# A change to a kernel

A Trainium2 kernel in raw Bass. Each change is traced through the code before it is run; then its result is given, and at the end why.

## The inputs

The reference program's inputs, by name, type and shape:

~~~text
x: float32 [4, 256, 256]
ctx_2048: float32 [4, 64, 256]
mask_BxS2_ik0: int32 [4, 64]
mask_Bx1xSxS2_ff0: float32 [4, 1, 256, 64]
mask_BxS2_bf1: bool [4, 64]
L0_xattn_q_w: float32 [256, 256]
L0_xattn_q_b: float32 [256]
L0_xattn_kv_w: float32 [256, 512]
L0_xattn_kv_b: float32 [512]
L0_xattn_out_w: float32 [256, 256]
L0_xattn_out_b: float32 [256]
L0_xattn_postnorm_w: float32 [256]
L0_xattn_mlp_w1: float32 [256, 1024]
L0_xattn_mlp_b1: float32 [1024]
L0_xattn_mlp_w2: float32 [1024, 256]
L0_xattn_mlp_b2: float32 [256]
L1_xattn_Wq: float32 [256, 256]
L1_xattn_bq: float32 [256]
L1_xattn_Wk: float32 [256, 64]
L1_xattn_bk: float32 [64]
L1_xattn_Wv: float32 [256, 64]
L1_xattn_bv: float32 [64]
L1_xattn_Wo: float32 [256, 256]
L1_xattn_bo: float32 [256]
L1_xattn_gamma: float32 [256]
L1_xattn_beta: float32 [256]
L2_xattn_ln1_scale: float32 [256]
L2_xattn_ln1_offset: float32 [256]
L2_xattn_wq1: float32 [256, 2048]
L2_xattn_bq1: float32 [2048]
L2_xattn_wk1: float32 [256, 2048]
L2_xattn_bk1: float32 [2048]
L2_xattn_wv1: float32 [256, 2048]
L2_xattn_bv1: float32 [2048]
L2_xattn_wo1: float32 [2048, 256]
L2_xattn_bo1: float32 [256]
L2_xattn_bias_k1: float32 [1, 1, 16, 128]
L2_xattn_bias_v1: float32 [1, 1, 16, 128]
L2_xattn_ln2_scale: float32 [256]
L2_xattn_ln2_offset: float32 [256]
L2_xattn_wq2: float32 [256, 2048]
L2_xattn_bq2: float32 [2048]
L2_xattn_wk2: float32 [256, 2048]
L2_xattn_bk2: float32 [2048]
L2_xattn_wv2: float32 [256, 2048]
L2_xattn_bv2: float32 [2048]
L2_xattn_wo2: float32 [2048, 256]
L2_xattn_bo2: float32 [256]
L2_xattn_bias_k2: float32 [1, 1, 16, 128]
L2_xattn_bias_v2: float32 [1, 1, 16, 128]
L2_xattn_ln_mlp_scale: float32 [256]
L2_xattn_ln_mlp_offset: float32 [256]
L2_xattn_w_fc1: float32 [256, 1024]
L2_xattn_b_fc1: float32 [1024]
L2_xattn_w_fc2: float32 [1024, 256]
L2_xattn_b_fc2: float32 [256]
L3_xattn_ln1_w: float32 [256]
L3_xattn_ln1_b: float32 [256]
L3_xattn_q_w: float32 [256, 256]
L3_xattn_q_b: float32 [256]
L3_xattn_k_w: float32 [256, 256]
L3_xattn_k_b: float32 [256]
L3_xattn_v_w: float32 [256, 256]
L3_xattn_v_b: float32 [256]
L3_xattn_cproj_w: float32 [256, 256]
L3_xattn_cproj_b: float32 [256]
L3_xattn_ln2_w: float32 [256]
L3_xattn_ln2_b: float32 [256]
L3_xattn_fc_w: float32 [256, 1024]
L3_xattn_fc_b: float32 [1024]
L3_xattn_proj_w: float32 [1024, 256]
L3_xattn_proj_b: float32 [256]
~~~

## The kernel

This version passes the check below. Parts that the changes do not touch are left out, as marked.

~~~python
from contextlib import ExitStack
import concourse.bass as bass
from concourse import mybir
P = 128
B, S, D, T = 4, 256, 256, 64
NQ = B * S // P
NC = D // P
F = 4 * D
NF = F // P
H2, DH2 = 16, 128
# ... lines 11 to 16 stand in the diff
ALU = mybir.AluOpType
ACT = mybir.ActivationFunctionType
AX = mybir.AxisListType.X
# ... lines 20 to 22 left out
COLUMNS = [
# ... lines 24 to 37 left out
        self.filled, self.drained = filled, drained
# ... lines 39 to 42 left out
    def take(self, key, drains=1, among=(0, 1, 2)):
        s = next(x for x in self.order if x in among)
        before = self.owed[s]
# ... lines 46 to 51 left out
    def slot(self, key):
        return self.tiles[key][0]
    def full(self, key):
        s, n, _ = self.tiles[key]
        return self.filled[s], n
    def empty(self, key):
        s, _, n = self.tiles[key]
        return self.drained[s], n
def build(nc, t, out):
    ctx = ExitStack()
    with ctx:
        def sb(name, shape, dt=F32):
            return ctx.enter_context(nc.sbuf_tensor(name, shape, dt))
        def sem(name):
            return ctx.enter_context(nc.semaphore(name))
        wide_ps = ctx.enter_context(nc.psum_tensor("wide_ps", [P, 3, 1024], F32))
        narrow_ps = ctx.enter_context(nc.psum_tensor("narrow_ps", [P, 2, 512], F32))
        wide = Ring([sem(f"wide{i}_filled") for i in range(3)], [sem(f"wide{i}_drained") for i in range(3)])
        narrow = Ring([sem(f"narrow{i}_filled") for i in range(2)], [sem(f"narrow{i}_drained") for i in range(2)])
        ident = sb("ident", [P, P])
# ... lines 72 to 89 stand in the diff
        mv = sb("mv", [P, NQ, 2])
        veps = sb("veps", [P, NQ])
        rstd = sb("rstd", [P, NQ])
        scoresb = sb("scoresb", [P, 3, 16 * 65])
# ... lines 94 to 98 left out
        probsbT = sb("probsbT", [16, 2, P])
        mx = sb("mx", [P, 3, 16])
        sums = sb("sums", [P, 3, 16])
# ... lines 102 to 107 stand in the diff
        headbuf = sb("headbuf", [P, 1568])
        heads = headbuf[:].rearrange("p (a n) -> p a n", a=2)
        kT2 = headbuf[:, 0:NC * KEYS0].rearrange("p (c n) -> p c n", c=NC)
# ... lines 111 to 113 left out
        w0 = wstream
# ... lines 115 to 122 left out
        v_w1 = wsmall[:, 640:768].rearrange("p (c n) -> p c n", c=NC)
        out_w1 = wsmall[:, 768:1280].rearrange("p (c n) -> p c n", c=NC)
        vpad1 = region[:, 0:8192].rearrange("p (b r n) -> p b r n", b=B, r=16)
        kbd1 = region[:, 8192:16384].rearrange("p (c b h k) -> p c b h k", c=NC, b=B, h=16)
        G = region[:, 0:NC * H2 * NK2].rearrange("p (c h k) -> p c h k", c=NC, h=H2)
        VW = region[:, 8224:8224 + 8192].rearrange("p (b r n) -> p b r n", b=B, r=8)
        cB = xq[:, 0:H2 * NK2].rearrange("p (h k) -> p h k", h=H2)
# ... lines 130 to 133 left out
        proj_w3 = wstream[:, 6144:8192].rearrange("p (c n) -> p c n", c=NF)
        w3 = [wsmall[:, i * 512:(i + 1) * 512].rearrange("p (c n) -> p c n", c=NC) for i in range(4)]
# ... lines 136 to 142 stand in the diff
        link_pool = sem("pool_step")
        cols_zeroed = sem("cols_zeroed")
        stat_ready = sem("stat_ready")
        rstd_ready = sem("rstd_ready")
        xn_ready = sem("xn_ready")
        x2_ready = sem("x2_ready")
        row_added = sem("row_added")
        vzero = sem("vpad_zeroed")
        kbd_ready = sem("kbd_ready")
        vpad_ready = sem("vpad_ready")
        wk_ready = sem("wk_replicated")
        ctxd_ready = sem("ctx_doubled")
        max_ready = sem("max_ready")
        shifted = sem("scores_shifted")
        exp_done = sem("exp_done")
# ... lines 158 to 170 stand in the diff
        def column(name, i=0):
            r = colrow[name][0] + i
            return col[:, r // P, r % P:r % P + 1]
        def row(name):
            i = ROWS.index(name)
            return rows[:, i, :]
        units0 = [(b, q, r) for b in range(B) for q in range(2) for r in range(8)]
        units1 = [(q, c) for q in range(NQ) for c in range(NC)]
        units2 = [(q,) for q in range(NQ)]
        units3 = [(q,) for q in range(NQ)]
        base = {}
# ... lines 182 to 194 stand in the diff
            return bass.AP(tensor=a.tensor, offset=a.offset, ap=[list(a.ap[0])] + [list(d) for d in dims])
        def colrange(name):
# ... lines 197 to 200 left out
        def _(pe):
            mm = nc.tensor.matmul
            def take_wide(key, drains=1, among=(0, 1, 2)):
                s, before = wide.take(key, drains, among)
                if before:
                    pe.wait_ge(wide.drained[s], before)
                return wide_ps[:, s, :], wide.filled[s]
            def take_narrow(key, drains=1):
                s, before = narrow.take(key, drains)
                if before:
                    pe.wait_ge(narrow.drained[s], before)
                return narrow_ps[:, s, :], narrow.filled[s]
# ... lines 213 to 223 left out
            def norm_turn(k):
                turn(("ln", k), xn, lambda q: pe.wait_ge(xn_ready, k * NQ + q + 1), 2)
# ... lines 226 to 252 left out
            def project(layer, q, w, aokeys):
                ps, filled = take_narrow(("proj", layer, q))
                for key in aokeys:
                    pe.wait_ge(*narrow.empty(key))
# ... lines 257 to 259 left out
            def turn_probs(u):
                ps, filled = take_wide(("T", u), among=TURNS)
                pe.wait_ge(prob_ready, probcount[u + 1])
                n = 5 if u < len(units0) else 8
# ... lines 264 to 275 stand in the diff
            ps, filled = take_wide("ctxT")
            for c in range(NC):
                for j in range(2):
# ... lines 279 to 284 stand in the diff
            pe.wait_ge(ctxd_ready, 1)
            def keys0(b):
                ps, filled = take_wide(("k0", b), 2)
# ... lines 288 to 336 left out
            for step in range(-3, n0 + 2):
# ... lines 338 to 343 left out
                if 0 <= step - 1 < n0:
                    values0(step - 1)
# ... lines 346 to 371 stand in the diff
                if i == 0:
                    pe.wait_ge(*wide.empty(("q", 1, 0)))
                    pe.wait_ge(*wide.empty(("q", 1, 1)))
                    pe.wait_ge(kbd_ready, 2 * B + 2)
# ... lines 376 to 406 left out
            def head_products2(a, h):
# ... lines 408 to 420 left out
                for kc in range(NC):
                    m = nc.tensor.transpose(ps[:, 512 + kc * P:512 + (kc + 1) * P], wq[:, kc, o:o + P], ident[:])
                m.then_inc(filled, 1)
# ... lines 424 to 429 stand in the diff
                    hb = heads[:, h % 2, :]
                    ps, filled = take_wide(("G", a, h))
                    pe.wait_ge(*wide.empty(("kvq", a, h)))
                    pe.wait_ge(bias_key, a * H2 + h + 1)
# ... lines 434 to 465 left out
            def attend2(a):
                u0 = base["2a" if a == 0 else "2b"]
                for h in range(H2):
                    pe.wait_ge(*wide.empty(("G", a, h)))
                for step in range(-3, NQ + 1):
                    if 0 <= step < NQ:
# ... lines 472 to 480 stand in the diff
                            m = nc.tensor.transpose(ps[0:16, P:2 * P], probsb[:, (u0 + step) % 2, :], ident[:])
                        m.then_inc(filled, 1)
                    if step >= 1:
                        q = step - 1
# ... lines 485 to 491 stand in the diff
                        for r in range(8):
                            mm(ps[:, 0:D], probsT[:, u % 2, r * P:(r + 1) * P], VW[:, q // 2, r, :],
                               start=r == 0, stop=False)
                        mm(ps[:, 0:D], probsbT[:, u % 2, :], vwb[:, :], start=False, stop=True).then_inc(filled, 1)
            precompute2(0)
# ... lines 497 to 509 stand in the diff
                ps, filled = take_wide(("S", base["3"] + q), among=SCORES)
                if q == 0:
                    pe.wait_ge(*wide.empty(("q", 3, 0)))
                    pe.wait_ge(*wide.empty(("q", 3, 1)))
                    pe.wait_ge(kbd_ready, 2 * B + 4)
# ... lines 515 to 542 left out
        def _(sp):
# ... lines 544 to 582 left out
            sp.dma_start(*halves(fc1_w2, t["L2_xattn_w_fc1"])).then_inc(load["mlp2"], 16)
            sp.dma_start(*halves(fc2_w2, t["L2_xattn_w_fc2"])).then_inc(load["mlp2"], 16)
            sp.wait_ge(*wide.full(("VW", 1, 7)))
            sp.dma_start(*halves(fc_w3, t["L3_xattn_fc_w"])).then_inc(load["mlp3"], 16)
            sp.dma_start(*halves(proj_w3, t["L3_xattn_proj_w"])).then_inc(load["mlp3"], 16)
            for q in range(NQ):
                sp.wait_ge(*narrow.empty(("down", 2, q)))
                sp.dma_start(out.rearrange("b (h p) d -> p (b h) d", p=P)[:, q, :], xB[:, q, :]).then_inc(stored, 16)
            sp.wait_ge(stored, 16 * NQ)
        @block.scalar
# ... lines 593 to 599 stand in the diff
                if name in ("L0_k_b", "L0_v_b"):
                    src = t["L0_xattn_kv_b"].rearrange("(r p two) -> two r p", r=2, two=2)[int(name == "L0_v_b")]
                    load_rows(name, src, apart=True)
                elif name in ("L1_bk", "L1_bv"):
                    r, _ = colrow[name]
                    for c in range(NC):
                        src = t[key].rearrange("(k d) -> k d", d=8)[4 * c:4 * c + 4].unsqueeze(1).broadcast_to([4, 4, 8]).unsqueeze(0)
                        act.dma_start(colraw[r % P + c:r % P + c + 1, r // P, :].rearrange("p (a b c) -> p a b c", a=4, b=4),
                                      src).then_inc(load["cols"], 16)
# ... lines 609 to 612 left out
            def evac(dst, src, ring, key, **kw):
                nc.scalar.activation(dst, src, ACT.Identity, **kw).then_inc(ring.drained[ring.slot(key)], 1)
# ... lines 615 to 619 left out
            def norm_turned(k, w, b):
                for half in range(2):
                    key = (("ln", k), half)
                    act.wait_ge(*wide.full(key))
                    for c in range(NC):
                        kw = {"scale": column(w, c)}
                        if b:
                            kw["bias"] = column(b, c)
                        evac(actT[:, c, half * 512:(half + 1) * 512],
                             wide_ps[:, wide.slot(key), c * 512:(c + 1) * 512], wide, key, **kw)
# ... lines 630 to 657 left out
            def exp0(u):
                key = ("S", u)
                act.wait_ge(max_ready, u + 1)
                if u >= 3:
                    act.wait_ge(prob_ready, probcount[u - 2])
                for i in range(2):
                    nc.scalar.activation(scoresb[:, u % 3, i * KEYS0:(i + 1) * KEYS0],
                                         wide_ps[:, wide.slot(key), i * 512:i * 512 + KEYS0], ACT.Exp,
                                         scale=1.0 / 16, bias=mx[:, u % 3, i:i + 1],
                                         accum_out=sums[:, u % 3, i:i + 1]).then_inc(wide.drained[wide.slot(key)], 1)
            def exp(u, n):
                act.wait_ge(shifted, shiftcount[u + 1])
                nc.scalar.activation(scoresb[:, u % 3, 0:n], scoresb[:, u % 3, 0:n], ACT.Exp).then_inc(exp_done, 1)
            def attended(layer, q, c, vb):
# ... lines 672 to 683 stand in the diff
            for step in range(-2, n0 + 2):
                if step - 2 >= 0 and units0[step - 2][2] % 4 == 3:
                    b, q, r = units0[step - 2]
                    attended(0, 2 * b + q, r // 4, "L0_v_b")
                if 0 <= step < n0:
                    probs_turned(step)
                if step + 2 < n0:
# ... lines 691 to 706 stand in the diff
                    attended(1, *units1[step - 2], "L1_bv")
                if 0 <= step < n1:
                    probs_turned(base["1"] + step)
                if step + 2 < n1:
                    exp(base["1"] + step + 2, 1024)
            def head2(a, h):
                key = ("kvq", a, h)
                act.wait_ge(*wide.full(key))
                ps = wide_ps[:, wide.slot(key), :]
                hb = heads[:, h % 2, :]
                evac(hb[:, 0:256], ps[:, 0:256], wide, key, bias=column(f"L2_bk{a + 1}", h))
                evac(hb[:, 257:513], ps[:, 256:512], wide, key, bias=column(f"L2_bv{a + 1}", h))
                nc.scalar.copy(hb[:, 256:257], column(f"L2_bias_k{a + 1}", h)).then_inc(bias_key, 1)
# ... lines 720 to 730 stand in the diff
                    if h % 2 == 1:
                        key = ("VW", a, h // 2)
                        act.wait_ge(*wide.full(key))
                        evac(VW[:, :, h // 2, :], wide_ps[:, wide.slot(key), :].rearrange("p (b n) -> p b n", b=B), wide, key)
            def attend2(a):
                u0 = base["2a" if a == 0 else "2b"]
# ... lines 737 to 753 stand in the diff
                if step >= 2:
                    key = ("ao", 3, step - 2)
                    act.wait_ge(*narrow.full(key))
                    for c in range(NC):
                        evac(qT[:, c, qoff(step - 2)], narrow_ps[:, narrow.slot(key), c * P:(c + 1) * P], narrow, key,
                             bias=column("L3_v_b", c))
# ... lines 760 to 766 left out
        def _(dve):
            v = nc.vector
            chain = [0]
            def link(ins):
# ... lines 771 to 799 stand in the diff
                key = ("S", u)
                dve.wait_ge(*wide.full(key))
                dve.wait_ge(prob_ready, probcount[u - 2])
                s3 = scoresb[:, u % 3, 0:16 * n_scores].rearrange("p (h k) -> p h k", h=16)
                v.scalar_tensor_tensor(out=s3[:, :, 0:T], in0=wide_ps[:, wide.slot(key), :].rearrange("p (h k) -> p h k", h=16),
                                       scalar=scale, in1=addend, op0=ALU.mult, op1=ALU.add
                                       ).then_inc(wide.drained[wide.slot(key)], 1)
                dve.wait_ge(*wide.empty(key))
                if bias:
                    bias(s3[:, :, T])
                v.tensor_reduce(mx[:, u % 3, :], s3, AX, ALU.max).then_inc(max_ready, 1)
            def middle(u, n_scores):
                dve.wait_ge(exp_done, shiftcount[u + 1])
                s3 = scoresb[:, u % 3, 0:16 * n_scores].rearrange("p (h k) -> p h k", h=16)
                link(v.tensor_reduce(sums[:, u % 3, :], s3, AX, ALU.add))
                v.reciprocal(rcp[:, u % 3, :], sums[:, u % 3, :]).then_inc(rcp_ready, 1)
            v.memset(colraw[:].rearrange("p a b -> p (a b)"), 0.0).then_inc(cols_zeroed, 1)
            link(v.memset(bvhot[:].rearrange("p a b -> p (a b)"), 0.0))
            dve.wait_ge(load["masks"], 48)
# ... lines 819 to 835 left out
            def front0(u):
                b, q, r = units0[u]
                key = ("S", u)
                dve.wait_ge(*wide.full(key))
# ... lines 840 to 844 left out
                link(v.tensor_reduce(mx[:, u % 3, 4:6], ps[:, :, 0:KEYS0], AX, ALU.max))
                v.tensor_scalar(mx[:, u % 3, 0:2], mx[:, u % 3, 4:6], -1.0 / 16, None, ALU.mult).then_inc(max_ready, 1)
# ... lines 847 to 867 stand in the diff
            for b in range(B):
                for c in range(NC):
                    for i in range(2):
                        dst = diagonal(region, b * 2048 + c * 1024 + 8 * i, [(288, 4), (144, 2), (1, 8)])
                        src = ps[:, b * 64 + c * 32:b * 64 + (c + 1) * 32].rearrange("p (k d) -> p k d", d=8).unsqueeze(2).broadcast_to([P, 4, 2, 8])
# ... lines 873 to 889 stand in the diff
                ps = wide_ps[:, wide.slot(key), :]
                v.tensor_copy(heads[:, h % 2, 513:769], ps[:, 512:768]).then_inc(wide.drained[wide.slot(key)], 1)
                v.tensor_tensor(vwb[:, :], ps[0:16, 768:1024], vwb[:, :], ALU.add
                                ).then_inc(wide.drained[wide.slot(key)], 1)
            def precompute2(a):
# ... lines 895 to 898 left out
                for h in range(H2):
# ... lines 900 to 902 left out
                    key = ("G", a, h)
# ... lines 904 to 919 stand in the diff
                        q = step + 2
                        b = q // 2
                        if q == 0:
                            for h in range(H2 - 2, H2):
                                dve.wait_ge(*narrow.empty(("cB", a, h)))
                        def bias(dst):
                            key = ("X", a, step - 1)
                            dve.wait_ge(*narrow.full(key))
                            v.scalar_tensor_tensor(out=dst, in0=narrow_ps[:, narrow.slot(key), 0:16], scalar=DH2 ** -0.5,
                                                   in1=cB[:, :, NK2 - 1], op0=ALU.mult, op1=ALU.add
# ... lines 930 to 944 stand in the diff
            for b in range(B):
                for i in range(2):
                    dst = diagonal(region, 12288 + b * 1024 + 16 * i, [(512, NC), (P + 32, 4), (1, 16)])
# ... lines 948 to 965 stand in the diff
            chain = [0]
            def link(ins):
                chain[0] += 1
                ins.then_inc(link_pool, 1)
                pool.wait_ge(link_pool, chain[0])
            def head_mask(tile, width, heads_):
                link(g.memset(tile[:], 1.0))
                link(g.affine_select(out=tile[:], in_=tile[:], compare_op=ALU.is_ge, fill=0.0, base=0,
# ... lines 974 to 986 stand in the diff
                g.tensor_tensor(s3, s3, mx[:, u % 3, :].unsqueeze(2).broadcast_to([P, 16, n_scores]), ALU.subtract
                                ).then_inc(shifted, 1)
            def normalize(u, n_scores):
                pool.wait_ge(rcp_ready, u + 1)
                pool.wait_ge(*wide.full(("T", u - 2)))
                s3 = scoresb[:, u % 3, 0:16 * n_scores].rearrange("p (h k) -> p h k", h=16)
                g.tensor_tensor(probs[:, u % 2, :].rearrange("p (h k) -> p h k", h=16), s3[:, :, 0:T],
                                rcp[:, u % 3, :].unsqueeze(2).broadcast_to([P, 16, T]), ALU.mult).then_inc(prob_ready, 1)
                if n_scores > T:
                    g.tensor_tensor(probsb[:, u % 2, :], s3[:, :, T], rcp[:, u % 3, :], ALU.mult).then_inc(prob_ready, 1)
            def normalize0(u):
                pool.wait_ge(rcp_ready, u + 1)
                if u >= 2:
                    pool.wait_ge(*wide.full(("T", u - 2)))
                s3 = scoresb[:, u % 3, 0:2 * KEYS0].rearrange("p (i k) -> p i k", i=2)
                for lo, hi, o in ((0, S, 0), (S, KEYS0, 2 * S)):
                    n = hi - lo
                    g.tensor_tensor(probs[:, u % 2, o:o + 2 * n].rearrange("p (i k) -> p i k", i=2), s3[:, :, lo:hi],
                                    rcp[:, u % 3, 0:2].unsqueeze(2).broadcast_to([P, 2, n]), ALU.mult).then_inc(prob_ready, 1)
            def spread_keys0(b):
                pool.wait_ge(*wide.empty(("k0", b)))
                for c in range(NC):
                    g.tensor_tensor(kbd0[b % 2][:, c], kT2[:, c, :].unsqueeze(1).broadcast_to([P, 8, KEYS0]),
                                    head16[:].unsqueeze(2).broadcast_to([P, 8, KEYS0]), ALU.mult).then_inc(kbd_ready, 1)
            def spread_keys(layer, kbd, mask, heads_):
                pool.wait_ge(*wide.empty(("k", layer)))
                for c in range(NC):
                    g.tensor_tensor(kbd[:, c],
                                    kT2[:, c, 0:256].rearrange("p (b k) -> p b k", b=B).unsqueeze(2).broadcast_to([P, B, heads_, T]),
                                    mask[:].unsqueeze(1).unsqueeze(3).broadcast_to([P, B, heads_, T]), ALU.mult
                                    ).then_inc(kbd_ready, 1)
# ... lines 1018 to 1023 left out
            pool.wait_ge(*wide.empty("ctxT"))
# ... lines 1025 to 1027 left out
            for i in range(2):
                g.memset(vpad0[i], 0.0).then_inc(vzero, 1)
# ... lines 1030 to 1087 stand in the diff
    from concourse.bass_utils import run_bass_kernel_spmd
    nc = bacc.Bacc("TRN2", target_bir_lowering=False, num_devices=1)
# ... lines 1090 to 1100 left out
~~~

## The check

Each version is built for the chip and then run in the instruction-level simulator with its race detector on. The run must end, and the outputs must be finite and agree with the reference within bounds. A version can fail by a data race, a semaphore race, a deadlock, NaN or inf, wrong values, a read of memory that it has not written, or a refusal by the build. The simulator fills memory that was never written with NaN and refuses most reads of bytes that still belong to an earlier tile.

## Change 1, to the kernel above

~~~diff
--- before.py
+++ after.py
@@ -11,6 +11,7 @@
 NK2 = B * T + 1
 KEYS0 = S + T
 GROUP = 4
+TURN_AT = 4
 NEG0 = -1.0e30
 NEG3 = -3.4028234663852886e38
 SCORES, TURNS = (0, 1), (2,)
@@ -72,18 +73,17 @@
         head16 = sb("head16", [P, 8])
         head8 = sb("head8", [P, 16])
         mhalf = sb("mhalf", [P, 1])
-        colraw = sb("colraw", [P, 2, P])
-        col = sb("col", [P, 2, P])
+        col = sb("col", [P, 3, P])
         rows = sb("rows", [P, len(ROWS), D])
         mask0 = sb("mask0", [P, B, T])
         mask1 = sb("mask1", [P, NQ, T])
         mask3 = sb("mask3", [P, B, T])
         xq = sb("xq", [P, 4112])
-        xA = xq[:, 0:2048].rearrange("p (q d) -> p q d", q=NQ)
+        xA = xq[:, 2064:4112].rearrange("p (q d) -> p q d", q=NQ)
         xB = sb("xB", [P, NQ, D])
         xn = sb("xn", [P, NQ, D])
         actT = sb("actT", [P, NC, B * S])
-        qT = xq[:, 2048:4096].rearrange("p (c n) -> p c n", c=NC)
+        qT = xq[:, 0:2048].rearrange("p (c n) -> p c n", c=NC)
         ctxT = sb("ctxT", [P, NC, B * T])
         ctxD = sb("ctxD", [P, NC, B, 2, T])
         stats = sb("stats", [P, NQ, 6])
@@ -102,6 +102,7 @@
         rcp = sb("rcp", [P, 3, 16])
         wstream = sb("wstream", [P, 8192])
         wsmall = sb("wsmall", [P, 2048])
+        colraw = wsmall[:, 1280:1664].rearrange("p (a n) -> p a n", a=3)
         wkrep = sb("wkrep", [P, NC, NC, P])
         bvhot = sb("bvhot", [P, H2, H2])
         vwb = sb("vwb", [16, D])
@@ -136,7 +137,7 @@
         kbd3 = region[:, 8192:12288].rearrange("p (c b h k) -> p c b h k", c=NC, b=B, h=8)
         vpad3 = region[:, 12288:16384].rearrange("p (b r n) -> p b r n", b=B, r=8)
         load = {k: sem("loaded_" + k) for k in
-                ("x", "ctx", "cols", "rows", "masks", "w0", "mlp0", "w1", "w3", "mlp2", "mlp3")}
+                ("x", "ctx", "cols0", "cols", "rows", "masks", "w0", "mlp0", "w1", "w3", "mlp2", "mlp3")}
         ring_loaded = [sem("ring0_loaded"), sem("ring1_loaded")]
         consts = sem("consts_ready")
         link_dve = sem("dve_step")
@@ -158,13 +159,14 @@
         rcp_ready = sem("rcp_ready")
         prob_ready = sem("probs_normalized")
         bias_key = sem("bias_key_copied")
+        bias_turned = sem("bias_probs_copied")
         hot_ready = sem("bias_values_spread")
         ring_used = sem("ring_chunk_used")
         stored = sem("out_stored")
         colrow = {}
         n = 0
         for name, k in COLUMNS:
-            if n // P != (n + k - 1) // P:
+            if n // P != (n + k - 1) // P or name == "L1_bq":
                 n = -(-n // P) * P
             colrow[name] = (n, k)
             n += k
@@ -182,13 +184,21 @@
         probcount = [0]
         shiftcount = [0]
         at = 0
-        LOADS = {"cols": len(COLUMNS) + 2}
+        LOADS = {"cols0": 5, "cols": len(COLUMNS) - 5 + 2}
         for name, us in (("0", units0), ("1", units1), ("2a", units2), ("2b", units2), ("3", units3)):
             base[name] = at
             at += len(us)
             for _ in us:
                 probcount.append(probcount[-1] + (1 if name in "13" else 2))
                 shiftcount.append(shiftcount[-1] + (name != "0"))
+        def done0(step):
+            return (step - 3) // 8 if 0 <= step - 3 < len(units0) and units0[step - 3][2] == 7 else None
+        def done1(step):
+            return units1[step - 3][0] if 0 <= step - 3 < len(units1) and units1[step - 3][1] == 1 else None
+        def done2(step):
+            return step - 2 if 0 <= step - 2 < NQ else None
+        def done3(step):
+            return step - 3 if 0 <= step - 3 < NQ else None
         qoff = lambda q: slice(q * P, (q + 1) * P)
         def diagonal(tile, offset, dims, width=None):
             a = tile[:, offset:offset + 1] if len(tile.shape) == 2 else tile[:].rearrange("p a b -> p (a b)")[:, offset:offset + 1]
@@ -264,12 +274,20 @@
                 for j in range(n):
                     m = nc.tensor.transpose(ps[:, j * P:(j + 1) * P], probs[:, u % 2, j * P:(j + 1) * P], ident[:])
                 m.then_inc(filled, 1)
+            def values_small(layer, wv, nv):
+                ps, filled = take_wide(("v", layer), 16 if layer == 1 else 8)
+                for b in range(B):
+                    for kc in range(NC):
+                        m = mm(ps[:, b * nv:(b + 1) * nv], ctxD[:, kc, b, :, :].rearrange("p a k -> p (a k)"),
+                               wv[:, kc, :], start=kc == 0, stop=kc == NC - 1)
+                m.then_inc(filled, 1)
+            def keys_small(layer, wk):
+                ps, filled = take_wide(("k", layer), 2)
+                for c in range(NC):
+                    for kc in range(NC):
+                        m = mm(ps[:, c * 256:(c + 1) * 256], wk(kc, c), ctxT[:, kc, :], start=kc == 0, stop=kc == NC - 1)
+                m.then_inc(filled, 1)
             pe.wait_ge(consts, 1)
-            pe.wait_ge(load["cols"], 16 * LOADS["cols"])
-            ps, filled = take_wide("cols")
-            for i in range(2):
-                m = nc.tensor.transpose(ps[:, i * P:(i + 1) * P], colraw[:, i, :], ident[:])
-            m.then_inc(filled, 1)
             pe.wait_ge(load["x"], 16)
             turn("x0T", xA)
             pe.wait_ge(load["ctx"], 16)
@@ -279,6 +297,9 @@
                     m = nc.tensor.transpose(ps[:, c * 256 + j * P:c * 256 + (j + 1) * P],
                                             xn[:, j, c * P:(c + 1) * P], ident[:])
             m.then_inc(filled, 1)
+            pe.wait_ge(load["cols0"], 16 * LOADS["cols0"])
+            ps, filled = take_wide("cols0")
+            nc.tensor.transpose(ps[:, 0:P], colraw[:, 0, :], ident[:]).then_inc(filled, 1)
             pe.wait_ge(load["w0"], 16 * 3)
             queries(0, q_w0, "x0T")
             pe.wait_ge(*wide.empty("ctxT"))
@@ -346,26 +367,20 @@
                 if step - 2 >= 0 and units0[step - 2][2] == 7:
                     q = (step - 2) // 8
                     project(0, q, out_w0, [("ao", 0, q, 0), ("ao", 0, q, 1)])
+            pe.wait_ge(load["cols"], 16 * LOADS["cols"])
+            ps, filled = take_wide("cols")
+            for i in range(2):
+                m = nc.tensor.transpose(ps[:, i * P:(i + 1) * P], colraw[:, 1 + i, :], ident[:])
+            m.then_inc(filled, 1)
+            pe.wait_ge(wk_ready, 2)
+            keys_small(1, lambda kc, c: wkrep[:, kc, c, :])
             norm_turn(0)
             pe.wait_ge(load["mlp0"], 32)
             mlp(0, 0, mlp_w1_0, mlp_w2_0)
             turn("x1T", xA, lambda q: pe.wait_ge(*narrow.empty(("down", 0, q))))
             pe.wait_ge(load["w1"], 16 * 4)
             queries(1, q_w1, "x1T")
-            def keys_small(layer, wk, wv, nv):
-                ps, filled = take_wide(("k", layer), 2)
-                for c in range(NC):
-                    for kc in range(NC):
-                        m = mm(ps[:, c * 256:(c + 1) * 256], wk(kc, c), ctxT[:, kc, :], start=kc == 0, stop=kc == NC - 1)
-                m.then_inc(filled, 1)
-                ps, filled = take_wide(("v", layer), 16 if layer == 1 else 8)
-                for b in range(B):
-                    for kc in range(NC):
-                        m = mm(ps[:, b * nv:(b + 1) * nv], ctxD[:, kc, b, :, :].rearrange("p a k -> p (a k)"),
-                               wv[:, kc, :], start=kc == 0, stop=kc == NC - 1)
-                m.then_inc(filled, 1)
-            pe.wait_ge(wk_ready, 2)
-            keys_small(1, lambda kc, c: wkrep[:, kc, c, :], v_w1, 64)
+            values_small(1, v_w1, 64)
             def scores1(i):
                 q, c = units1[i]
                 ps, filled = take_wide(("S", base["1"] + i), among=SCORES)
@@ -424,6 +439,8 @@
             def precompute2(a):
                 head_products2(a, 0)
                 for h in range(H2):
+                    if a == 1 and h == TURN_AT:
+                        norm_turn(3)
                     if h + 1 < H2:
                         head_products2(a, h + 1)
                     wo = weights2(a, h)[3]
@@ -472,9 +489,10 @@
                         turn_probs(u0 + step)
                     if step + 3 < NQ:
                         scores2(a, step + 3)
+                    if step >= 1:
+                        pe.wait_ge(bias_turned, a * NQ + step)
                     if step < NQ:
-                        both = step >= 0 and step + 3 < NQ
-                        ps, filled = take_narrow(("X", a, step), 2 if both else 1)
+                        ps, filled = take_narrow(("X", a, step), int(step + 3 < NQ))
                         if step + 3 < NQ:
                             m = scores2_bias(ps, step + 3)
                         if step >= 0:
@@ -485,7 +503,7 @@
                         u = u0 + q
                         ps, filled = take_narrow(("proj", 2 + a, q))
                         pe.wait_ge(*wide.empty(("T", u)))
-                        pe.wait_ge(*narrow.empty(("X", a, q)))
+                        pe.wait_ge(bias_turned, a * NQ + q + 1)
                         if q == 0:
                             for r in range(8):
                                 pe.wait_ge(*wide.empty(("VW", a, r)))
@@ -497,13 +515,13 @@
             norm_turn(2)
             attend2(0)
             precompute2(1)
-            norm_turn(3)
             attend2(1)
+            pe.wait_ge(load["w3"], 64)
+            keys_small(3, lambda kc, c: w3[1][:, kc, c * P:(c + 1) * P])
+            values_small(3, w3[2], 256)
             norm_turn(4)
             pe.wait_ge(load["mlp2"], 32)
             mlp(1, 4, fc1_w2, fc2_w2)
-            pe.wait_ge(load["w3"], 64)
-            keys_small(3, lambda kc, c: w3[1][:, kc, c * P:(c + 1) * P], w3[2], 256)
             norm_turn(5)
             queries(3, w3[0], ("ln", 5))
             def scores3(q):
@@ -593,7 +611,8 @@
         def _(act):
             def load_rows(name, src, apart=False):
                 r, k = colrow[name]
-                act.dma_start(colraw[r % P:r % P + k, r // P, :], src, allow_slow_non_contiguous=apart).then_inc(load["cols"], 16)
+                act.dma_start(colraw[r % P:r % P + k, r // P, :], src, allow_slow_non_contiguous=apart
+                              ).then_inc(load["cols0" if name[:2] == "L0" else "cols"], 16)
             act.wait_ge(cols_zeroed, 1)
             for name, k in COLUMNS:
                 key = name[:3] + "xattn_" + name[3:]
@@ -672,12 +691,17 @@
                 key = ("ao", layer, q, c)
                 act.wait_ge(*narrow.full(key))
                 evac(qT[:, c, qoff(q)], narrow_ps[:, narrow.slot(key), 0:P], narrow, key, bias=column(vb, c))
-            act.wait_ge(*wide.full("cols"))
-            evac(col[:], wide_ps[:, wide.slot("cols"), 0:256].rearrange("p (a b) -> p a b", a=2), wide, "cols")
+            def keys_small(layer, kb):
+                key = ("k", layer)
+                act.wait_ge(*wide.full(key))
+                for c in range(NC):
+                    evac(kT2[:, c, 0:256], wide_ps[:, wide.slot(key), c * 256:(c + 1) * 256], wide, key, bias=column(kb, c))
             turned("x0T", actT)
             act.wait_ge(*wide.full("ctxT"))
             evac(ctxT[:], wide_ps[:, wide.slot("ctxT"), 0:512].rearrange("p (c n) -> p c n", c=NC), wide, "ctxT")
-            act.wait_ge(*wide.empty("cols"))
+            act.wait_ge(*wide.full("cols0"))
+            evac(col[:, 0, :], wide_ps[:, wide.slot("cols0"), 0:P], wide, "cols0")
+            act.wait_ge(*wide.empty("cols0"))
             queries(0, "L0_q_b")
             keys0(0)
             n0 = len(units0)
@@ -691,16 +715,14 @@
                     exp0(step + 2)
                 if 0 <= step < n0 and step % 16 == 4 and step // 16 + 1 < B:
                     keys0(step // 16 + 1)
+            act.wait_ge(*wide.full("cols"))
+            evac(col[:, 1:3, :], wide_ps[:, wide.slot("cols"), 0:256].rearrange("p (a b) -> p a b", a=2), wide, "cols")
+            act.wait_ge(*wide.empty("cols"))
+            keys_small(1, "L1_bk")
             norm_turned(0, "L0_postnorm_w", None)
             mlp(0, ACT.Gelu_apprx_tanh, "L0_mlp_b1")
             turned("x1T", actT)
             queries(1, "L1_bq")
-            def keys_small(layer, kb):
-                key = ("k", layer)
-                act.wait_ge(*wide.full(key))
-                for c in range(NC):
-                    evac(kT2[:, c, 0:256], wide_ps[:, wide.slot(key), c * 256:(c + 1) * 256], wide, key, bias=column(kb, c))
-            keys_small(1, "L1_bk")
             n1 = len(units1)
             for step in range(-2, n1 + 2):
                 if step - 2 >= 0:
@@ -720,11 +742,13 @@
             def precompute2(a):
                 head2(a, 0)
                 for h in range(H2):
+                    if a == 1 and h == TURN_AT:
+                        norm_turned(3, "L2_ln2_scale", "L2_ln2_offset")
                     if h + 1 < H2:
                         head2(a, h + 1)
                     key = ("cB", a, h)
                     act.wait_ge(*narrow.full(key))
-                    if a == 0 and h == 0:
+                    if a == 0 and h == 8:
                         act.wait_ge(xn_ready, 2 * NQ)
                     nc.scalar.mul(cB[:, h, :], narrow_ps[:, narrow.slot(key), 0:NK2], DH2 ** -0.5
                                   ).then_inc(narrow.drained[narrow.slot(key)], 1)
@@ -737,17 +761,19 @@
                 for step in range(-2, NQ):
                     if step >= 0:
                         probs_turned(u0 + step)
+                        act.wait_ge(*narrow.full(("X", a, step)))
+                        nc.scalar.copy(probsbT[:, (u0 + step) % 2, :], narrow_ps[0:16, narrow.slot(("X", a, step)), P:2 * P]
+                                       ).then_inc(bias_turned, 1)
                     if step + 2 < NQ:
                         exp(u0 + step + 2, 16 * 65)
             precompute2(0)
             norm_turned(2, "L2_ln1_scale", "L2_ln1_offset")
             attend2(0)
             precompute2(1)
-            norm_turned(3, "L2_ln2_scale", "L2_ln2_offset")
             attend2(1)
+            keys_small(3, "L3_k_b")
             norm_turned(4, "L2_ln_mlp_scale", "L2_ln_mlp_offset")
             mlp(1, ACT.Gelu, "L2_b_fc1")
-            keys_small(3, "L3_k_b")
             norm_turned(5, "L3_ln1_w", "L3_ln1_b")
             queries(3, "L3_q_b")
             for step in range(-2, NQ + 2):
@@ -771,29 +797,35 @@
                 chain[0] += 1
                 ins.then_inc(link_dve, 1)
                 dve.wait_ge(link_dve, chain[0])
-            def stat(k, q, src, ready, eps, rms):
-                ready(q)
+            def stat(k, q):
+                src, eps = NORMS[k]
                 link(v.bn_stats(stats[:, q, :], src[:, q, :]))
                 link(v.bn_aggr(mv[:, q, :], stats[:, q, :]))
-                if rms:
+                if k == 0:
                     link(v.scalar_tensor_tensor(out=mv[:, q, 1:2], in0=mv[:, q, 0:1], scalar=mv[:, q, 0:1],
                                                 in1=mv[:, q, 1:2], op0=ALU.mult, op1=ALU.add))
                 v.tensor_scalar_add(veps[:, q:q + 1], mv[:, q, 1:2], eps).then_inc(stat_ready, 1)
-            def norm(k, src, ready, eps, rms=False):
-                stat(k, 0, src, ready, eps, rms)
-                for q in range(NQ):
-                    if q + 1 < NQ:
-                        stat(k, q + 1, src, ready, eps, rms)
-                    dve.wait_ge(rstd_ready, k * NQ + q + 1)
-                    if rms:
-                        ins = v.tensor_scalar(xn[:, q, :], src[:, q, :], rstd[:, q:q + 1], None, ALU.mult)
-                    else:
-                        ins = v.tensor_scalar(xn[:, q, :], src[:, q, :], mv[:, q, 0:1], rstd[:, q:q + 1],
-                                              ALU.subtract, ALU.mult)
-                    ins.then_inc(xn_ready, 1)
+            def norm(k, q):
+                src, _ = NORMS[k]
+                dve.wait_ge(rstd_ready, k * NQ + q + 1)
+                if k == 0:
+                    ins = v.tensor_scalar(xn[:, q, :], src[:, q, :], rstd[:, q:q + 1], None, ALU.mult)
+                else:
+                    ins = v.tensor_scalar(xn[:, q, :], src[:, q, :], mv[:, q, 0:1], rstd[:, q:q + 1],
+                                          ALU.subtract, ALU.mult)
+                ins.then_inc(xn_ready, 1)
+            NORMS = [(xB, 1e-6), (xA, 1e-6), (xB, 1e-5), (xB, 1e-5), (xB, 1e-5), (xB, 1e-5), (xB, 1e-5)]
+            def stream_norm(k, q, before, key, dst, n):
+                if before is not None and k is not None:
+                    norm(k, before)
+                if q is not None:
+                    add_residual(key, dst, q, n)
+                    if k is not None:
+                        dve.wait_ge(*narrow.empty(key))
+                        stat(k, q)
             def add_residual(key, dst, q, n):
                 dve.wait_ge(*narrow.full(key))
-                dve.wait_ge(row_added, n)
+                dve.wait_ge(row_added, n * NQ + q + 1)
                 v.tensor_tensor(dst[:, q, :], narrow_ps[:, narrow.slot(key), 0:D], dst[:, q, :], ALU.add
                                 ).then_inc(narrow.drained[narrow.slot(key)], 1)
             def front(u, n, scale, addend, n_scores, bias=None):
@@ -847,21 +879,20 @@
             def middle0(u):
                 dve.wait_ge(*wide.empty(("S", u)))
                 v.reciprocal(rcp[:, u % 3, 0:2], sums[:, u % 3, 0:2]).then_inc(rcp_ready, 1)
-            dve.wait_ge(*wide.empty("cols"))
             values0(0)
             n0 = len(units0)
-            for step in range(-2, n0 + 3):
-                if step - 3 >= 0 and units0[step - 3][2] == 7:
-                    add_residual(("proj", 0, (step - 3) // 8), xB, (step - 3) // 8, 1)
+            for step in range(-2, n0 + 4):
                 if 0 <= step < n0:
                     middle0(step)
                 if step + 2 < n0:
                     front0(step + 2)
                 if 0 <= step < n0 and step % 16 == 4 and step // 16 + 1 < B:
                     values0(step // 16 + 1)
-            norm(0, xB, lambda q: dve.wait_ge(*narrow.empty(("proj", 0, q))), 1e-6, rms=True)
+                q = done0(step)
+                stream_norm(0, q, done0(step - 1), ("proj", 0, q), xB, 0)
+            dve.wait_ge(*wide.empty("cols"))
             for q in range(NQ):
-                add_residual(("down", 0, q), xA, q, 2)
+                add_residual(("down", 0, q), xA, q, 1)
             dve.wait_ge(*wide.full(("v", 1)))
             dve.wait_ge(vzero, 3)
             ps = wide_ps[:, wide.slot(("v", 1)), :]
@@ -873,17 +904,15 @@
                         v.tensor_copy(dst[64 * i:64 * i + 64], src[64 * i:64 * i + 64]
                                       ).then_inc(wide.drained[wide.slot(("v", 1))], 1)
             n1 = len(units1)
-            for step in range(-2, n1 + 3):
-                if step - 3 >= 0 and units1[step - 3][1] == 1:
-                    q = units1[step - 3][0]
-                    add_residual(("proj", 1, q), xA, q, 3)
+            for step in range(-2, n1 + 4):
                 if 0 <= step < n1:
                     middle(base["1"] + step, T)
                 if step + 2 < n1:
                     q, c = units1[step + 2]
                     front(base["1"] + step + 2, 1024, 8 ** -0.5,
                           mask1[:, q, :].unsqueeze(1).broadcast_to([P, 16, T]), T)
-            norm(1, xA, lambda q: dve.wait_ge(*narrow.empty(("proj", 1, q))), 1e-6)
+                q = done1(step)
+                stream_norm(1, q, done1(step - 1), ("proj", 1, q), xA, 2)
             def head2(a, h):
                 key = ("kvq", a, h)
                 dve.wait_ge(*wide.full(key))
@@ -904,16 +933,16 @@
                     dve.wait_ge(*wide.full(key))
                     v.tensor_copy(G[:, :, h, :], wide_ps[:, wide.slot(key), :].rearrange("p (c n) -> p c n", c=NC)[:, :, 0:NK2]
                                   ).then_inc(wide.drained[wide.slot(key)], 1)
+                    if a == 0 and h >= 8:
+                        dve.wait_ge(x2_ready, h - 7)
+                        stat(2, h - 8)
+                        if h >= 9:
+                            norm(2, h - 9)
+                if a == 0:
+                    norm(2, NQ - 1)
             def attend2(a, rows_before):
                 u0 = base["2a" if a == 0 else "2b"]
-                for step in range(-2, NQ + 2):
-                    if 0 <= step - 1 < NQ:
-                        key = ("X", a, step - 1)
-                        dve.wait_ge(*narrow.full(key))
-                        v.tensor_copy(probsbT[:, (u0 + step - 1) % 2, :], narrow_ps[0:16, narrow.slot(key), P:2 * P]
-                                      ).then_inc(narrow.drained[narrow.slot(key)], 1)
-                    if step >= 2:
-                        add_residual(("proj", 2 + a, step - 2), xB, step - 2, rows_before)
+                for step in range(-2, NQ + 3):
                     if 0 <= step < NQ:
                         middle(u0 + step, 65)
                     if step + 2 < NQ:
@@ -930,15 +959,12 @@
                                                    ).then_inc(narrow.drained[narrow.slot(key)], 1)
                             dve.wait_ge(*narrow.empty(key))
                         front(u0 + q, 1024, DH2 ** -0.5, cB[:, :, b * T:(b + 1) * T], 65, bias)
+                    q = done2(step)
+                    stream_norm(3 + a, q, done2(step - 1), ("proj", 2 + a, q), xB, rows_before)
             precompute2(0)
-            norm(2, xB, lambda q: dve.wait_ge(x2_ready, q + 1), 1e-5)
-            attend2(0, 4)
+            attend2(0, 3)
             precompute2(1)
-            norm(3, xB, lambda q: dve.wait_ge(*narrow.empty(("proj", 2, q))), 1e-5)
-            attend2(1, 5)
-            norm(4, xB, lambda q: dve.wait_ge(*narrow.empty(("proj", 3, q))), 1e-5)
-            for q in range(NQ):
-                add_residual(("down", 1, q), xB, q, 6)
+            attend2(1, 4)
             dve.wait_ge(*wide.full(("v", 3)))
             dve.wait_ge(vzero, 4)
             ps = wide_ps[:, wide.slot(("v", 3)), :]
@@ -948,18 +974,19 @@
                     src = ps[:, b * 256:(b + 1) * 256].rearrange("p (c j two d) -> p c j two d", c=NC, two=2, d=16)[:, :, :, i, :]
                     v.tensor_copy(dst[64 * i:64 * i + 64], src[64 * i:64 * i + 64]
                                   ).then_inc(wide.drained[wide.slot(("v", 3))], 1)
-            norm(5, xB, lambda q: dve.wait_ge(*narrow.empty(("down", 1, q))), 1e-5)
-            for step in range(-2, NQ + 3):
-                if step >= 3:
-                    add_residual(("proj", 4, step - 3), xB, step - 3, 7)
+            for q in range(NQ):
+                stream_norm(5, q, q - 1 if q else None, ("down", 1, q), xB, 5)
+            norm(5, NQ - 1)
+            for step in range(-2, NQ + 4):
                 if 0 <= step < NQ:
                     middle(base["3"] + step, T)
                 if step + 2 < NQ:
                     q = step + 2
                     front(base["3"] + q, 1024, 0.25, mask3[:, q // 2, :].unsqueeze(1).broadcast_to([P, 16, T]), T)
-            norm(6, xB, lambda q: dve.wait_ge(*narrow.empty(("proj", 4, q))), 1e-5)
+                q = done3(step)
+                stream_norm(6, q, done3(step - 1), ("proj", 4, q), xB, 6)
             for q in range(NQ):
-                add_residual(("down", 2, q), xB, q, 8)
+                add_residual(("down", 2, q), xB, q, 7)
         @block.gpsimd
         def _(pool):
             g = nc.gpsimd
@@ -974,13 +1001,17 @@
                                      pattern=[[-width, heads_]], channel_multiplier=1))
                 link(g.affine_select(out=tile[:], in_=tile[:], compare_op=ALU.is_ge, fill=0.0, base=width - 1,
                                      pattern=[[width, heads_]], channel_multiplier=-1))
-            def add_row(dst, src, name):
-                g.tensor_tensor(dst, src, row(name).unsqueeze(1).broadcast_to([P, NQ, D]), ALU.add
-                                ).then_inc(row_added, 1)
-            def rstds(k):
-                for q in range(NQ):
-                    pool.wait_ge(stat_ready, k * NQ + q + 1)
-                    g.tensor_tensor(rstd[:, q:q + 1], veps[:, q:q + 1], mhalf[:], ALU.pow).then_inc(rstd_ready, 1)
+            def add_row(q, dst, src, name):
+                g.tensor_tensor(dst[:, q, :], src[:, q, :], row(name), ALU.add).then_inc(row_added, 1)
+            def rstd_of(k, q):
+                pool.wait_ge(stat_ready, k * NQ + q + 1)
+                g.tensor_tensor(rstd[:, q:q + 1], veps[:, q:q + 1], mhalf[:], ALU.pow).then_inc(rstd_ready, 1)
+            def stream_norm(k, q, before, name):
+                if q is not None:
+                    rstd_of(k, q)
+                if before is not None and name:
+                    pool.wait_ge(xn_ready, k * NQ + before + 1)
+                    add_row(before, xB, xB, name)
             def shift(u, n_scores):
                 pool.wait_ge(max_ready, u + 1)
                 s3 = scoresb[:, u % 3, 0:16 * n_scores].rearrange("p (h k) -> p h k", h=16)
@@ -1030,58 +1061,52 @@
             spread_keys0(0)
             pool.wait_ge(load["rows"], 16 * len(ROWS))
             pool.wait_ge(load["x"], 16)
-            add_row(xB[:], xA, "L0_out_b")
-            pool.wait_ge(row_added, 1)
-            pool.wait_ge(*wide.full(("x0T", 1)))
-            add_row(xA, xA, "L0_mlp_b2")
-            for step in range(len(units0)):
-                normalize0(step)
-                if step % 16 == 4 and step // 16 + 1 < B:
-                    spread_keys0(step // 16 + 1)
-            rstds(0)
+            for q in range(NQ):
+                add_row(q, xB, xA, "L0_out_b")
             pool.wait_ge(load["w1"], 64)
             for kc in range(NC):
                 g.tensor_copy(wkrep[:, kc].rearrange("p c (k r d) -> p (c k) r d", r=4, d=8),
                               k_w1[:, kc].rearrange("p (k d) -> p k d", d=8).unsqueeze(2).broadcast_to([P, 8, 4, 8])
                               ).then_inc(wk_ready, 1)
+            for step in range(len(units0) + 4):
+                if step < len(units0):
+                    normalize0(step)
+                if step == 0:
+                    pool.wait_ge(*wide.full(("x0T", 1)))
+                    pool.wait_ge(row_added, NQ)
+                    for q in range(NQ):
+                        add_row(q, xA, xA, "L0_mlp_b2")
+                if step % 16 == 4 and step // 16 + 1 < B:
+                    spread_keys0(step // 16 + 1)
+                stream_norm(0, done0(step), None, None)
+            spread_keys(1, kbd1, head8, 16)
             pool.wait_ge(*narrow.full(("down", 0, NQ - 1)))
             g.memset(region[:, 0:8192], 0.0).then_inc(vzero, 1)
             pool.wait_ge(*wide.full(("x1T", 1)))
-            add_row(xA, xA, "L1_bo")
-            spread_keys(1, kbd1, head8, 16)
-            def attend(first, n, n_scores):
-                for step in range(-2, n):
-                    if step >= 0:
+            for q in range(NQ):
+                add_row(q, xA, xA, "L1_bo")
+            def attend(first, n, n_scores, k, done, name):
+                for step in range(-2, n + 4):
+                    if 0 <= step < n:
                         normalize(first + step, n_scores)
                     if step + 2 < n:
                         shift(first + step + 2, n_scores)
-            attend(base["1"], len(units1), T)
-            rstds(1)
+                    stream_norm(k, done(step), done(step - 1), name)
+            attend(base["1"], len(units1), T, 1, done1, None)
             for q in range(NQ):
                 pool.wait_ge(xn_ready, NQ + q + 1)
                 link(g.tensor_tensor(xn[:, q, :], xn[:, q, :], row("L1_gamma"), ALU.mult))
                 g.tensor_tensor(xB[:, q, :], xn[:, q, :], row("L1_beta"), ALU.add).then_inc(x2_ready, 1)
-            rstds(2)
-            pool.wait_ge(xn_ready, 3 * NQ)
-            add_row(xB[:], xB[:], "L2_bo1")
-            attend(base["2a"], NQ, 65)
-            rstds(3)
-            pool.wait_ge(xn_ready, 4 * NQ)
-            add_row(xB[:], xB[:], "L2_bo2")
-            attend(base["2b"], NQ, 65)
+            for q in range(NQ + 1):
+                stream_norm(2, q if q < NQ else None, q - 1 if q else None, "L2_bo1")
+            attend(base["2a"], NQ, 65, 3, done2, "L2_bo2")
+            attend(base["2b"], NQ, 65, 4, done2, "L2_b_fc2")
             pool.wait_ge(*narrow.full(("proj", 3, NQ - 1)))
             g.memset(region[:, 12288:16384], 0.0).then_inc(vzero, 1)
-            rstds(4)
-            pool.wait_ge(xn_ready, 5 * NQ)
-            add_row(xB[:], xB[:], "L2_b_fc2")
             spread_keys(3, kbd3, head16, 8)
-            rstds(5)
-            pool.wait_ge(xn_ready, 6 * NQ)
-            add_row(xB[:], xB[:], "L3_cproj_b")
-            attend(base["3"], NQ, T)
-            rstds(6)
-            pool.wait_ge(xn_ready, 7 * NQ)
-            add_row(xB[:], xB[:], "L3_proj_b")
+            for q in range(NQ + 1):
+                stream_norm(5, q if q < NQ else None, q - 1 if q else None, "L3_cproj_b")
+            attend(base["3"], NQ, T, 6, done3, "L3_proj_b")
 def kernel(**inputs):
     import numpy as np
     import concourse.bacc as bacc
~~~

### Trace

1. The hunks, in order.
- Constants and buffers: `TURN_AT`; `col` grows to three blocks; `colraw` becomes `wsmall[:, 1280:1664]`; `xA` and `qT` swap places in `xq`.
- Semaphores: `cols0` and `bias_turned` are new; columns break at `L1_bq`; `done0` to `done3` are new.
- PE: `cols0` is transposed early and `cols` late; keys and values are split and moved; `norm_turn(3)` moves into `precompute2(1)`; X drains only `int(step + 3 < NQ)`.
- ACT: matching moves; it now copies `probsbT`; the `cB` guard moves to h == 8.
- DVE: norms are streamed per row block; the `probsbT` copy is removed.
- Pool: row additions per block, early `wkrep`, streamed rstds, earlier `spread_keys`.

2. Columns. `LOADS` gives 5 DMAs to `cols0`. The printed L0 names are q_b, k_b, v_b, postnorm_w and mlp_b1, which is five. L1_bk and L1_bv issue two DMAs each, hence the `+ 2`. The DVE memset precedes them through `cols_zeroed`. `out_w1` ends at 1280, so the printed layer 1 weights miss `colraw`. w3 covers those bytes; its SP wait is left out. Space falls by 1024 bytes for `colraw` and grows by 512 for `col`.

3. Column readers. ACT evacuates `cols0` and waits `wide.empty("cols0")` before `queries(0, "L0_q_b")`; it evacuates blocks 1 and 2 before `keys_small(1, "L1_bk")`. Both reads follow their writes.

4. `xq`. qT is 0:2048, xA is 2064:4112 and cB[h] starts at 257h. Head 7 ends at 2056, below 2064; head 8 covers 2056:2313. `if a == 0 and h == 8: act.wait_ge(xn_ready, 2 * NQ)` waits for 16, the last layer 1 norm reading xA. For heads 0 to 7 the old qT readers are PE projections issued before the cB matmul whose full ACT awaits. This closes.

5. Early keys. Does `kT2` lose layer 0 keys? ACT waits for ("k", 1), which PE issues after the layer 0 scores, and those need `kbd0`, hence Pool's finished reads. `kbd1` at 8192:16384 follows `wide.empty(("k", 1))`, after PE's layer 0 attention. The MLP's hidden buffer is left out. Pool now waits for `load["w1"]` before normalizing; SP's lines before that load are left out too.

6. `row_added`, waits `n * NQ + q + 1`. xB L0_out_b gives 1 to 8; xA L0_mlp_b2 9 to 16, used with n = 1; L1_bo 17 to 24, n = 2; bo1 n = 3; bo2 n = 4; b_fc2 n = 5; cproj n = 6; proj_b n = 7. Every call agrees. Pool adds a row only after `xn_ready` says that DVE has read that block.

7. Streamed norms. In layer 0, unit 7 gives q = 0 at step 10 and its norm at step 11; unit 63 gives q = 7 at step 66 and its norm at 67, the last of `range(-2, n0 + 4)`. In layer 1 these are 18 and 19 with n1 = 16. In attend2, q = 7 falls at step 9 and its norm at 10, the last of `range(-2, NQ + 3)`. Pool ranges reach the same steps. Is there a cycle? At attend2 step s, Pool normalizes s and shifts s+2 before waiting for stat s-2. DVE posts middle s, front s+2 and that stat in that order; its norm s-3 needs the rstd of Pool step s-1. No cycle appears.

8. Norm 2 inside `precompute2(0)`: h = 8 does stat 0, h = 9 stat 1 and norm 0, h = 15 stat 7 and norm 6, then norm 7. `x2_ready` waits run 1 to 8, and Pool reaches them without needing DVE's G copies. `xn` rewriting by norm 3 follows PE's `norm_turn(2)` through the filled ("proj", 2, q). `norm_turn(3)` reads blocks finished in `attend2(0)`, and ACT takes its turn at the same h = 4.

9. Layer 3 preparation. The keys and values follow `attend2(1)` on PE; DVE drains v3 after `vzero` reaches 2 + 1 + 1 = 4. `kbd_ready` still reaches 2B + 4. `kbd3` overwrites VW bytes only after ("k", 3), behind the last projection. No cycle is seen.

10. `probsbT`. ACT writes slot u % 2 after X(step) is full. PE issued proj(step-2), the older reader of that slot, before X(step), and the Trainium skill's TensorE page says matmuls complete in program order. PE then waits `bias_turned, a * NQ + q + 1`. Reuse of X's PSUM slot is guarded by `pe.wait_ge(bias_turned, a * NQ + step)` as well as DVE's drain. For step 5 to 7 there are no DVE drains, yet `bias_turned` still holds PE. Neither the bytes nor the counts race.

11. X's bank. One narrow slot is 512 fp32, one 2 KiB bank. For steps 0 to 4 X holds bias scores for step + 3 in columns 0:16 and transposed probabilities in 128:256. DVE reads `narrow_ps[:, narrow.slot(key), 0:16]`; ACT now reads `narrow_ps[0:16, ..., P:2 * P]`. Both share partitions 0 to 15, so one bank and quadrant. Formerly DVE did both reads. Is either now ordered after the other?

12. Take X(0). ACT waits ("T", u0), then X(0) full, and copies. DVE reaches it at step 1 in front(u0 + 3): it waits S full, issued on PE before X(0); `prob_ready` for units before u0 + 1; then X(0) full. Its middle(u0 + 1) needs exp(u0 + 1), which ACT issues at step -1, ahead of the copy. No wait names `bias_turned`, whose only waiter is PE. ACT's next instruction, exp(u0 + 2), needs a shift from DVE's step 0, not this read. After the fill nothing orders the two reads; X(1) to X(4) repeat it.

13. The Trainium skill's PSUM page says that ScalarE-read against VectorE-read on one bank and quadrant collides even at disjoint columns, and asks for semaphore guarding by bank. The printed kvq evacuation keeps to this: ACT takes columns 0:512, DVE 512:1024, in two banks. The X pair does not.

14. Ranking. The buffer moves, counts and loops close on printed lines, apart from SP's waits and the hidden buffer's place. The one fault found is the unordered ACT and DVE access to X's bank, met first in `attend2(0)` at X(0). It is missing on every schedule, though whether the detector counts two reads as a conflict is less than certain. The forecast is a PSUM bank conflict reported as a data race.

Verdict before the run: it fails with a data race (chance of passing: 45 in 100).

### Result

The version failed with a data race.

~~~text
PsumBankConflict: PSUM bank conflict (core 0): DVE READ(narrow_ps) and the earlier Activation READ(narrow_ps) both use PSUM bank 7, partitions 0-31, and nothing orders them: the earlier instruction is Activation instruction #412 and engine DVE is only synchronized with Activation instructions through #410.
Prior Instruction I-4626 : ACT TensorCopy wait:S[narrow1_filled]>=38 out=[dt.float32@probsbT_set:[[256, 16], [1, 128]]] in=[dt.float32@narrow_ps_set+640:[[1024, 16], [1, 128]]]  update:S[bias_probs_copied]++1
Current Instruction I-6147 : DVE TensorScalarPtr wait:S[narrow1_filled]>=38 out=[dt.float32@scoresb_set+2144:[[3120, 128], [65, 16]]] in=[dt.float32@narrow_ps_set+512:[[1024, 128], [1, 16]], 0.08838834764831845, dt.float32@xq_set+256:[[4112, 128], [257, 16]]] op0=AluOpType.mult reverse0=False op1=AluOpType.add reverse1=False apply_transpose=False is_tensor_scalar_addr=False is_scalar_tensor_tensor=True is_tensor_tensor_scan=False negate_second_output=False  update:S[narrow1_drained]++1
~~~

## Trying a fix

Steps 11 to 13 found this fault. ACT's read at narrow_ps+640 is column 128 of slot 1, and DVE's at +512 is column 0: bank 7. The operands give units 80 and 83, so X(0). DVE needs bias_turned before that read; ACT already posts it.

~~~diff
--- before.py
+++ after.py
@@ -954,4 +954,6 @@
                         def bias(dst):
                             key = ("X", a, step - 1)
+                            if step >= 1:
+                                dve.wait_ge(bias_turned, a * NQ + step)
                             dve.wait_ge(*narrow.full(key))
                             v.scalar_tensor_tensor(out=dst, in0=narrow_ps[:, narrow.slot(key), 0:16], scalar=DH2 ** -0.5,
~~~

ACT's copy of X(step - 1) raises bias_turned to a * NQ + step, so each shared bank is read by ACT first and DVE second; X(-3) to X(-1) have no copy and need no wait. ACT reaches that copy after exp(u0 + step), which needs only DVE work already issued, so no cycle appears. Counts and space stay unchanged. The remaining risk is a later fault, in attend2(1) or layer 3, that this stop hid. Chance of passing: 84 in 100.

The patched version passed the check.

The run confirms that one DVE wait orders every X bank that ACT and DVE share, in X(0) to X(4) of both `attend2` calls, and that no fault hidden behind it stops the check; the patched version was not run on a chip. The patch cures the fault and keeps the copy on ACT. It gives up the overlap of the two reads: DVE's bias read waits for ACT's copy.

## Why change 1 failed

The deciding rule is the Trainium skill's PSUM page: two engines on one bank and quadrant collide, reads against reads included, even at disjoint columns. Before the change DVE did both reads, so its own queue kept them apart. By that page, reads that overlap on a chip raise `PSUM_COLLISION` and mostly return wrong data.

The trace in hindsight. The forecast was right, and steps 11 to 13 decided it.

Step 6 is false where it says that Pool adds a row only after `xn_ready`. That holds from `L2_bo1` on. The additions of `L0_out_b` wait for `load["rows"]` and `load["x"]`, those of `L0_mlp_b2` for ("x0T", 1) full with `row_added`, and those of `L1_bo` for ("x1T", 1) full. The counts of that step and the forecast do not depend on it.

Step 2 rested on left-out lines for the L0 column list and the SP wait, and step 5 for the MLP hidden buffer and SP's lines before the `load["w1"]` load. Step 14's doubt whether the detector counts two reads as a conflict is settled: it does. The trace named no second fault. The patched version keeps the streamed norms, buffer moves and key split and passes the check, which answers the remaining doubts for the simulator only.

To carry over. When a read of a PSUM tile is moved to another engine, check every other engine's access to that bank and quadrant, reads and disjoint columns included, for a wait or a chain of waits that orders the two; a semaphore that only the matmul engine waits on does not order two readers of the same fill, unless the second reader also waits for something that the matmul engine does after that wait.
